# A change to a kernel

A Trainium2 kernel in Tile for eight cores. Each change is traced through the code before it is run; then its result is given, and at the end why.

## The inputs

From the reference program:

~~~python
kernel_name = 'mk_prb_d2_jaxref_r8_ee9512'
~~~

The reference program's inputs, by name, type and shape, before any split over the cores:

~~~text
L0_attn_x: bfloat16 [8, 512, 128]
L0_attn_kernel: bfloat16 [3, 16, 128, 64]
L0_attn_WO: bfloat16 [1, 1024, 128]
L0_ffn_W_r: bfloat16 [128, 128]
L0_ffn_W_k: bfloat16 [128, 128]
L0_ffn_W_v: bfloat16 [128, 128]
L0_ffn_mu_r: bfloat16 [128]
L0_ffn_mu_k: bfloat16 [128]
L1_attn_Wq: bfloat16 [256, 128]
L1_attn_Wk: bfloat16 [256, 128]
L1_attn_Wv: bfloat16 [128, 128]
L1_attn_Wo: bfloat16 [128, 128]
L1_attn_gamma: bfloat16 [16]
L1_attn_beta: bfloat16 [16]
L1_ffn_router_w: bfloat16 [8, 128]
L1_ffn_w1: bfloat16 [8, 128, 512]
L1_ffn_b1: bfloat16 [8, 512]
L1_ffn_w2: bfloat16 [8, 512, 128]
L1_ffn_b2: bfloat16 [8, 128]
~~~

## The kernel

This version passes the check below.

~~~python
import concourse.bass as bass
import concourse.tile as tile
from concourse import mybir
from concourse.masks import make_identity
F32 = mybir.dt.float32
BF = mybir.dt.bfloat16
I32 = mybir.dt.int32
ALU = mybir.AluOpType
ACT = mybir.ActivationFunctionType
AX = mybir.AxisListType
ET = mybir.EngineType
S = 512
C = 128
H0 = 16
D0 = 64
E = 8
HID = 512
CAP = 129
ROUNDS = 7
GUARD = 40.0
FORCE_SAFE = False
def input_shard_spec():
    return {"L0_attn_x": (("core_a", "core_b", "hbm"), None, None)}
class Plan:
    def __init__(self, slots, start, given):
        self.ops, self.slots, self.start, self.given = [], dict(slots), dict(start), dict(given)
    def op(self, eng, dur, fn, needs=(), gives=(), alloc=None, frees=None):
        self.ops.append(dict(eng=eng, dur=dur, fn=fn, needs=tuple(needs), gives=tuple(gives), alloc=alloc, frees=frees, i=len(self.ops)))
    def run(self):
        ops = self.ops
        maker = {t: o for o in ops for t in o["gives"]}
        users = {}
        for o in ops:
            for t in o["needs"]:
                assert t in maker or t in self.given, t
                users.setdefault(t, []).append(o)
        prio = {}
        def rank(o):
            if o["i"] not in prio:
                prio[o["i"]] = o["dur"] + max([rank(u) + 0.2 for t in o["gives"] for u in users.get(t, [])], default=0.0)
            return prio[o["i"]]
        for o in ops:
            rank(o)
        done = {t: (v, None) for t, v in self.given.items()}
        free = dict(self.start)
        avail = {c: [0.0] * n for c, n in self.slots.items()}
        held = {}
        left = list(ops)
        order = []
        while left:
            best = None
            for o in left:
                if any(t not in done for t in o["needs"]):
                    continue
                t0 = free[o["eng"]]
                for t in o["needs"]:
                    w, e = done[t]
                    t0 = max(t0, w + (0.13 if e == o["eng"] else 0.2))
                if o["alloc"]:
                    a = avail[o["alloc"][0]]
                    if not a:
                        continue
                    t0 = max(t0, min(a))
                key = (round(t0, 1), -prio[o["i"]], o["i"])
                if best is None or key < best[0]:
                    best = (key, t0, o)
            assert best is not None, [o["gives"] for o in left]
            _, t0, o = best
            left.remove(o)
            end = t0 + o["dur"]
            free[o["eng"]] = end
            if o["alloc"]:
                a = avail[o["alloc"][0]]
                a.remove(min(a))
                held[o["alloc"][1]] = o["alloc"][0]
            if o["frees"]:
                avail[held.pop(o["frees"])].append(end + 0.2)
            for t in o["gives"]:
                done[t] = (end, o["eng"])
            order.append((t0, o["i"], o))
        order.sort(key=lambda x: x[:2])
        return [o for _, _, o in order]
def kernel(tc, ins, outs):
    nc = tc.nc
    out = outs[0]
    x_in = ins["L0_attn_x"]
    V, A, T, G = nc.vector, nc.scalar, nc.tensor, nc.gpsimd
    with (
        tc.sbuf_pool(name="const", bufs=1) as cp,
        tc.sbuf_pool(name="work", bufs=2) as wp,
        tc.psum_pool(name="psA", bufs=2) as psA,
        tc.psum_pool(name="psM", bufs=4) as psM,
    ):
        def mm():
            return psM.tile([128, 512], F32, name="mm", tag="mm")
        def mmb():
            return psM.tile([128, 512], BF, name="mmb", tag="mm")
        def big():
            return psA.tile([128, 2, 512], F32, name="sc", tag="sc")
        def flat(ap):
            return ap.rearrange("p a b -> p (a b)")
        def col(i, base=0):
            lo_ = base + 256 * (i // 2) + i % 2
            return slice(lo_, lo_ + 255, 2)
        def paired(ap):
            return ap.rearrange("c (h p t) -> c h t p", h=2, t=2)
        x_sb = cp.tile([128, 4, C], BF, name="x_sb")
        ker = ins["L0_attn_kernel"]
        wq = cp.tile([128, H0, D0], BF, name="wq")
        wk = cp.tile([128, H0, D0], BF, name="wk")
        wv = cp.tile([128, H0, D0], BF, name="wv")
        kv = [ker[i].rearrange("h m d -> m h d") for i in range(3)]
        HG = 4
        nc.sync.dma_start(out=x_sb[:].rearrange("p (h t) c -> p h (t c)", h=2), in_=x_in[0].rearrange("(h p t) c -> p h (t c)", h=2, t=2))
        nc.scalar.dma_start(out=wq[:, 0:HG], in_=kv[0][:, 0:HG])
        nc.sync.dma_start(out=wk[:, 0:HG], in_=kv[1][:, 0:HG])
        nc.scalar.dma_start(out=wq[:, HG:], in_=kv[0][:, HG:])
        nc.sync.dma_start(out=wk[:, HG:], in_=kv[1][:, HG:])
        nc.sync.dma_start(out=wv[:, 0:8], in_=kv[2][:, 0:8])
        nc.sync.dma_start(out=wv[:, 8:16], in_=kv[2][:, 8:16])
        wsm = cp.tile([128, 3, C], BF, name="wsm")
        for i, n in enumerate(["L0_ffn_W_r", "L0_ffn_W_k", "L0_ffn_W_v"]):
            nc.sync.dma_start(out=wsm[:, i, :], in_=ins[n][:, :])
        rows = cp.tile([1, 2 * C + 32], BF, name="rows")
        wo0 = cp.tile([128, 8, C], BF, name="wo0")
        wo_v = ins["L0_attn_WO"][0].rearrange("(d j hh) m -> hh d j m", j=8, hh=2)
        for hh in range(2):
            nc.sync.dma_start(out=wo0[64 * hh:64 * hh + 64, :, :], in_=wo_v[hh])
        w1qk = cp.tile([128, 4, C], BF, name="w1qk")
        nc.sync.dma_start(out=w1qk[:, 0:2, :], in_=ins["L1_attn_Wq"].rearrange("(i p) c -> p i c", p=128))
        nc.sync.dma_start(out=w1qk[:, 2:4, :], in_=ins["L1_attn_Wk"].rearrange("(i p) c -> p i c", p=128))
        w1vo = cp.tile([128, 2, C], BF, name="w1vo")
        nc.sync.dma_start(out=w1vo[:, 0, :], in_=ins["L1_attn_Wv"][:, :])
        nc.sync.dma_start(out=w1vo[:, 1, :], in_=ins["L1_attn_Wo"][:, :])
        rw = cp.tile([E, C], BF, name="rw")
        nc.sync.dma_start(out=rw[:], in_=ins["L1_ffn_router_w"][:, :])
        w1 = cp.tile([128, E, HID], BF, name="w1")
        hT = cp.tile([128, E, 4, S], BF, name="hT")
        w1b = hT[:].rearrange("p e k s -> p (e k s)")[:, 0:E * HID].rearrange("p (e h) -> p e h", e=E)
        w1_v = ins["L1_ffn_w1"].rearrange("e d h -> d e h")
        nc.sync.dma_start(out=w1[:], in_=w1_v)
        nc.sync.dma_start(out=w1b, in_=w1_v[127:128].to_broadcast([128, E, HID]))
        w2 = cp.tile([128, E, 4, C], BF, name="w2")
        nc.sync.dma_start(out=w2[:], in_=ins["L1_ffn_w2"].rearrange("e (k p) d -> p e k d", p=128))
        b2p = cp.tile([128, C], BF, name="b2p")
        ms = tc.manual_schedule(engines={ET.PE, ET.Activation, ET.DVE, ET.Pool})
        ms.__enter__()
        ident = cp.tile([128, 128], BF, name="ident")
        make_identity(nc, ident[:])
        nhalf = cp.tile([128, 4], F32, name="nhalf")
        G.memset(nhalf[:], -0.5)
        dum = cp.tile([1, 1], F32, name="dum")
        G.memset(dum[:], 0.0)
        onesf = cp.tile([128, 128], F32, name="onesf")
        G.memset(onesf[:], 1.0)
        xnT = cp.tile([128, S + 2], BF, name="xnT")
        G.memset(xnT[:, 0:2], 0.0)
        ones1 = cp.tile([1, 1], BF, name="ones1")
        identf = cp.tile([128, 128], F32, name="identf")
        bd = cp.tile([128, 8, 16], BF, name="bd")
        bdf = flat(bd[:])
        cent = cp.tile([128, 128], BF, name="cent")
        par = cp.tile([128, 2], F32, name="par")
        wide = cp.tile([128, 8], F32, name="wide")
        jst = cp.tile([128, ROUNDS], F32, name="jst")
        jv = cp.tile([128, 1], F32, name="jv")
        ii = cp.tile([128, 1], I32, name="ii")
        m127 = cp.tile([128, 2], F32, name="m127")
        G.memset(bd[:], 1.0)
        G.affine_select(out=bd[:], in_=bd[:], pattern=[[-16, 8], [0, 16]], compare_op=ALU.is_ge, fill=0.0, base=0, channel_multiplier=1)
        G.affine_select(out=bd[:], in_=bd[:], pattern=[[16, 8], [0, 16]], compare_op=ALU.is_ge, fill=0.0, base=15, channel_multiplier=-1)
        G.iota(ii[:], pattern=[[0, 1]], base=0, channel_multiplier=1)
        ssq = cp.tile([128, 2, 2], F32, name="ssq")
        safe = cp.tile([128, 3], F32, name="safe")
        lim = -1.0 if FORCE_SAFE else 2.0 * GUARD * 65536.0 / 128.0
        def sumsq(grp):
            hs = slice(0, HG) if grp == 0 else slice(HG, H0)
            n = (HG if grp == 0 else H0 - HG) * D0
            for i, w in enumerate([wq, wk]):
                junk = wp.tile([128, 1024], BF, name="junk", tag="junk")
                A.activation(out=junk[:, 0:n], in_=flat(w[:, hs]), func=ACT.Square, accum_out=ssq[:, grp, i:i + 1])
        def guard(grp):
            p = mm()
            for i in range(2):
                T.matmul(p[:, 0:1], lhsT=onesf[:], rhs=ssq[:, grp, i:i + 1], start=(i == 0), stop=(i == 1))
            V.tensor_scalar(out=safe[:, grp:grp + 1], in0=p[:, 0:1], scalar1=lim, scalar2=None, op0=ALU.is_lt)
        def both():
            V.tensor_tensor(out=safe[:, 2:3], in0=safe[:, 0:1], in1=safe[:, 1:2], op=ALU.mult)
        sumsq(0)
        def ln_stats(src, n, pow_now=True):
            st = wp.tile([128, 4, 6], F32, name="st")
            mv = wp.tile([128, 4, 2], F32, name="mv")
            for t in range(n):
                V.bn_stats(out=st[:, t, :], in_=src[t])
            for t in range(n):
                V.bn_aggr(out=mv[:, t, :], in_=st[:, t, :])
            ve = wp.tile([128, 4], F32, name="ve")
            V.tensor_scalar(out=ve[:, 0:n], in0=mv[:, 0:n, 1], scalar1=1e-5, scalar2=None, op0=ALU.add)
            rs = wp.tile([128, 4], F32, name="rs")
            if not pow_now:
                return mv, rs, ve
            G.tensor_tensor(out=rs[:, 0:n], in0=ve[:, 0:n], in1=nhalf[:, 0:n], op=ALU.pow)
            return mv, rs
        def ln_apply(src, n, mv, rs, xn):
            for t in range(n):
                V.tensor_scalar(out=xn[:, t, :], in0=src[t], scalar1=mv[:, t, 0:1], scalar2=rs[:, t:t + 1], op0=ALU.subtract, op1=ALU.mult)
        wqs = cp.tile([128, H0, D0], BF, name="wqs")
        def fold_q(grp, eng):
            hs = slice(0, HG) if grp == 0 else slice(HG, H0)
            eng.tensor_scalar(out=flat(wqs[:, hs]), in0=flat(wq[:, hs]), scalar1=safe[:, grp:grp + 1], scalar2=None, op0=ALU.mult)
        def dve_consts():
            V.scalar_tensor_tensor(out=cent[:], in0=bdf, scalar=-1.0 / 16, in1=ident[:], op0=ALU.mult, op1=ALU.add)
            V.tensor_copy(out=wide[:], in_=bd[:, :, 0])
            for o in range(2):
                V.tensor_reduce(out=par[:, o:o + 1], in_=wide[:, o:8:2], axis=AX.X, op=ALU.add)
            V.tensor_scalar(out=ii[:], in0=ii[:], scalar1=15, scalar2=None, op0=ALU.bitwise_and)
            V.tensor_copy(out=jv[:], in_=ii[:])
            V.tensor_scalar(out=jv[:], in0=jv[:], scalar1=1.0, scalar2=None, op0=ALU.add)
            for r in range(ROUNDS):
                V.tensor_scalar(out=jst[:, r:r + 1], in0=jv[:], scalar1=float(16.0 ** -(r + 1)), scalar2=None, op0=ALU.mult)
        src0 = [x_sb[:, t, :] for t in range(4)]
        mv0, rs0 = ln_stats(src0, 4)
        dve_consts()
        guard(0)
        fold_q(0, V)
        nc.gpsimd.dma_start(out=rows[:, 0:C], in_=ins["L0_ffn_mu_r"][None, :])
        nc.gpsimd.dma_start(out=rows[:, C:2 * C], in_=ins["L0_ffn_mu_k"][None, :])
        nc.gpsimd.dma_start(out=rows[:, 2 * C:2 * C + 16], in_=ins["L1_attn_gamma"][None, :])
        nc.gpsimd.dma_start(out=rows[:, 2 * C + 16:2 * C + 32], in_=ins["L1_attn_beta"][None, :])
        xn = cp.tile([128, 4, C], BF, name="xn0")
        ln_apply(src0, 4, mv0, rs0, xn)
        sumsq(1)
        tp = mmb()
        for t in range(4):
            T.transpose(tp[:, 128 * t:128 * t + 128], xn[:, t, :], ident[:])
        V.tensor_copy(out=paired(xnT[:, 2:2 + S]), in_=tp[:].rearrange("c (h t p) -> c h t p", h=2, t=2))
        xcur = xnT[:, 2:2 + S]
        SC = 1.0 / (D0 * D0 * H0)
        v_sb = cp.tile([128, 4, H0, D0 + 1], BF, name="v_sb")
        G.memset(v_sb[:, :, :, D0:D0 + 1], 1.0)
        qT = cp.tile([128, 8, S], BF, name="qT")
        kT = cp.tile([128, 8, S], BF, name="kT")
        attnT = cp.tile([128, 8, S], BF, name="attnT")
        pend = []
        later = []
        def projq(j):
            p = mm()
            T.matmul(p[:], lhsT=flat(wqs[:, 2 * j:2 * j + 2, :]), rhs=xcur, start=True, stop=True)
            pend.append(lambda: V.tensor_copy(out=qT[:, j, :], in_=p[:]))
        def projk(j):
            p = mm()
            T.matmul(p[:], lhsT=flat(wk[:, 2 * j:2 * j + 2, :]), rhs=xcur, start=True, stop=True)
            pend.append(lambda: (A.copy if j < 2 else V.tensor_copy)(out=kT[:, j, :], in_=p[:]))
        def projv(half, kt):
            p = mm()
            T.matmul(p[:], lhsT=xnT[:, 2 + 128 * kt:2 + 128 * kt + 128], rhs=flat(wv[:, 8 * half:8 * half + 8, :]), start=True, stop=True)
            pend.append(lambda: V.tensor_copy(out=v_sb[:, kt, 8 * half:8 * half + 8, 0:D0], in_=p[:].rearrange("p (a b) -> p a b", a=8)))
        def copies():
            while pend:
                pend.pop(0)()
        units = [(j, h) for j in range(4) for h in range(2)] + [(j, 0) for j in range(4, 8)] + [(j, 1) for j in range(4, 8)]
        eTs, aps, scs = {}, {}, {}
        def score(u, c):
            j, half = units[u]
            sc = big()
            for w in range(2):
                kt = 2 * c + w
                for hh in range(2):
                    lo = 64 * hh
                    T.matmul(sc[:, hh, 256 * w:256 * w + 256], lhsT=kT[lo:lo + 64, j, 128 * kt:128 * kt + 128], rhs=qT[lo:lo + 64, j, 256 * half:256 * half + 256], start=True, stop=True)
            scs[u, c] = sc
        def expo(u, c):
            if c == 0:
                eTs[u] = wp.tile([128, 2, 2, 512], BF, name="eT", tag="eT", bufs=3)
            A.activation(out=eTs[u][:, c], in_=scs.pop((u, c))[:], func=ACT.Exp, scale=SC)
        xt = {}
        def av_pe(u):
            j, half = units[u]
            eT = eTs.pop(u)
            a = mm()
            xt[u] = a
            for hh in range(2):
                for qt in range(2):
                    o = 65 * (2 * hh + qt)
                    for kt in range(4):
                        lo = 256 * (kt % 2) + 128 * qt
                        T.matmul(a[:, o:o + 65], lhsT=eT[:, kt // 2, hh, lo:lo + 128], rhs=v_sb[:, kt, 2 * j + hh, :], start=(kt == 0), stop=(kt == 3))
        def av_norm(u):
            av4 = xt[u][:, 0:260].rearrange("p (h q c) -> p h q c", h=2, q=2)
            rec = wp.tile([128, 2, 2], F32, name="rec", tag="rec")
            V.reciprocal(out=rec[:], in_=av4[:, :, :, D0])
            ap = wp.tile([128, 2, 2 * D0], BF, name="ap", tag="ap", bufs=3)
            V.tensor_tensor(out=ap[:].rearrange("p q (h d) -> p h q d", h=2), in0=av4[:, :, :, 0:D0], in1=rec[:].unsqueeze(3).to_broadcast([128, 2, 2, D0]), op=ALU.mult)
            aps[u] = ap
        tps = {}
        def tp_pe(u):
            ap = aps.pop(u)
            t_ = mmb()[:, 0:256]
            for q in range(2):
                T.transpose(t_[:, 128 * q:128 * q + 128], ap[:, q, :], ident[:])
            tps[u] = t_
        def tp_copy(u):
            j, half = units[u]
            V.tensor_copy(out=attnT[:, j, 256 * half:256 * half + 256], in_=tps.pop(u))
        xr = cp.tile([128, 4, C], F32, name="xr")
        v1 = cp.tile([128, 4, 16, 9], BF, name="v1")
        wos = cp.tile([128, 8, C], BF, name="wos")
        def fold_o():
            G.tensor_scalar(out=flat(wos[:]), in0=flat(wo0[:]), scalar1=safe[:, 2:3], scalar2=None, op0=ALU.mult)
        def pool_consts():
            G.memset(ones1[:], 1.0)
            G.tensor_copy(out=xr[:], in_=x_sb[:])
            make_identity(nc, identf[:])
            G.memset(m127[:], 1.0)
            G.affine_select(out=m127[:, 0:1], in_=m127[:, 0:1], pattern=[[0, 1]], compare_op=ALU.is_ge, fill=0.0, base=126, channel_multiplier=-1)
            G.affine_select(out=m127[:, 1:2], in_=m127[:, 1:2], pattern=[[0, 1]], compare_op=ALU.is_ge, fill=0.0, base=-127, channel_multiplier=1)
            G.memset(v1[:, :, :, 8:9], 1.0)
            G.memset(b2p[:], 0.0)
            for e in range(E):
                nc.gpsimd.dma_start(out=b2p[16 * e:16 * e + 1, :], in_=ins["L1_ffn_b2"][e:e + 1, :])
            for e in range(E):
                G.tensor_tensor(out=w1[:, e, :], in0=w1[:, e, :], in1=w1b[:, e, :], op=ALU.subtract)
            nc.gpsimd.dma_start(out=w1[127:128, :, :], in_=ins["L1_ffn_b1"][None, :, :])
        cols = cp.tile([128, 4], F32, name="cols")
        grow = cp.tile([1, 2, 8, 16], BF, name="grow")
        gb = cp.tile([128, 2, 2], F32, name="gb")
        om = cp.tile([128, 2], F32, name="om")
        mur, muk, gam, bet = (cols[:, i:i + 1] for i in range(4))
        def columns():
            for i in range(2):
                V.tensor_copy(out=grow[:, i], in_=rows[:, 2 * C + 16 * i:2 * C + 16 * i + 16].unsqueeze(1).to_broadcast([1, 8, 16]))
            p = mm()
            for i, r in enumerate([rows[:, 0:C], rows[:, C:2 * C], flat(grow[:, 0]), flat(grow[:, 1])]):
                T.matmul(p[:, i:i + 1], lhsT=r, rhs=ones1[:], start=True, stop=True)
            V.tensor_copy(out=cols[:], in_=p[:, 0:4])
            for o in range(2):
                V.tensor_scalar(out=gb[:, o, :], in0=cols[:, 2:4], scalar1=par[:, o:o + 1], scalar2=None, op0=ALU.mult)
            V.tensor_scalar(out=om[:], in0=cols[:, 0:2], scalar1=-1.0, scalar2=1.0, op0=ALU.mult, op1=ALU.add)
        wrT = cp.tile([128, 2, C], BF, name="wrT")
        wkT = cp.tile([128, 2, C], BF, name="wkT")
        wvT = cp.tile([128, C], BF, name="wvT")
        def ffn_weights():
            t_ = mmb()
            for i in range(3):
                T.transpose(t_[:, 128 * i:128 * i + 128], wsm[:, i, :], ident[:])
            for i, (mu, w) in enumerate([(mur, wrT), (muk, wkT)]):
                V.tensor_scalar(out=w[:, 0, :], in0=t_[:, 128 * i:128 * i + 128], scalar1=mu, scalar2=None, op0=ALU.mult)
                V.tensor_scalar(out=w[:, 1, :], in0=t_[:, 128 * i:128 * i + 128], scalar1=om[:, i:i + 1], scalar2=None, op0=ALU.mult)
            V.tensor_scalar(out=wvT[:], in0=t_[:, 256:384], scalar1=0.5, scalar2=None, op0=ALU.mult)
        th = cp.tile([128, 512], F32, name="th")
        kr = cp.tile([128, 512], BF, name="kr")
        ka = cp.tile([128, 512], BF, name="ka")
        resid = cp.tile([128, 512], F32, name="resid")
        def ffn_r():
            zp = mm()
            for t in range(4):
                T.matmul(zp[:, 128 * t:128 * t + 128], lhsT=xnT[:, col(t, 2)], rhs=wrT[:, 0, :], start=True, stop=False)
                T.matmul(zp[:, 128 * t:128 * t + 128], lhsT=xnT[:, col(t, 1)], rhs=wrT[:, 1, :], start=False, stop=True)
            later.append(lambda: A.activation(out=th[:], in_=zp[:], func=ACT.Tanh, scale=0.5))
        def ffn_k():
            kp = mm()
            T.matmul(kp[:], lhsT=wkT[:, 0, :], rhs=xcur, start=True, stop=False)
            T.matmul(kp[:], lhsT=wkT[:, 1, :], rhs=xnT[:, 1:1 + S], start=False, stop=True)
            V.tensor_scalar(out=kr[:], in0=kp[:], scalar1=0.0, scalar2=None, op0=ALU.max)
            G.tensor_tensor(out=ka[:], in0=kr[:], in1=kr[:], op=ALU.mult)
        def ffn_v():
            vp = mm()
            for t in range(4):
                T.matmul(vp[:, 128 * t:128 * t + 128], lhsT=ka[:, col(t)], rhs=wvT[:], start=True, stop=True)
            V.scalar_tensor_tensor(out=resid[:], in0=th[:], scalar=1.0, in1=vp[:], op0=ALU.add, op1=ALU.mult)
        w1qkT = cp.tile([128, 4 * C], BF, name="w1qkT")
        wvo = cp.tile([128, 264], BF, name="wvo")
        def l1_weights_a():
            p = mm()
            for i in range(4):
                T.matmul(p[:, 128 * i:128 * i + 128], lhsT=w1qk[:, i, :], rhs=cent[:], start=True, stop=True)
            V.tensor_copy(out=w1qkT[:], in_=p[:])
        def l1_weights_b():
            t_ = mmb()
            for i in range(2):
                T.transpose(t_[:, 128 * i:128 * i + 128], w1vo[:, i, :], ident[:])
            T.transpose(t_[:, 256:264], rw[:], ident[0:8, 0:8])
            V.tensor_copy(out=wvo[:], in_=t_[:, 0:264])
        flag = cp.tile([1, 1], I32, name="flag")
        def set_flag():
            V.tensor_scalar(out=flag[:], in0=safe[0:1, 2:3], scalar1=-1.0, scalar2=1.0, op0=ALU.mult, op1=ALU.add)
        def fallback(fv):
            wqf = wq[:].rearrange("p a b -> p (a b)")
            wkf = wk[:].rearrange("p a b -> p (a b)")
            wof = wo0[:].rearrange("p a b -> p (a b)")
            xrf = xr[:].rearrange("p a b -> p (a b)")
            with tc.If(fv == 1, preferred_fallthrough_block=False):
                xp = wp.tile([128, 2, 2, 128], BF, name="xp", bufs=1)
                V.tensor_copy(out=xp[:], in_=paired(xcur))
                with tc.For_i(0, 8 * 128, 128) as woff, tc.For_i(0, S, 128) as toff:
                    ws = wp.tile([128, 4, 128], BF, name="ws", bufs=1)
                    for i, w in enumerate([wqf, wkf, wof]):
                        V.tensor_copy(out=ws[:, i, :], in_=w[:, bass.ds(woff, 128)])
                    xs = wp.tile([128, 128], BF, name="xs", bufs=1)
                    V.tensor_copy(out=xs[:], in_=xp[:].rearrange("c h t p -> c (h t p)")[:, bass.ds(toff, 128)])
                    vs = wp.tile([128, 4, 2 * (D0 + 1)], BF, name="vs", bufs=1)
                    V.tensor_copy(out=vs[:], in_=v_sb[:].rearrange("p k h c -> p k (h c)")[:, :, bass.ds((woff // 128) * (2 * (D0 + 1)), 2 * (D0 + 1))])
                    p = mm()
                    T.matmul(p[:], lhsT=ws[:, 1, :], rhs=xcur, start=True, stop=True)
                    ks = wp.tile([128, S], BF, name="ks", bufs=1)
                    V.tensor_copy(out=ks[:], in_=p[:])
                    p = mm()
                    T.matmul(p[:, 0:128], lhsT=ws[:, 0, :], rhs=xs[:], start=True, stop=True)
                    qs = wp.tile([128, 128], BF, name="qs", bufs=1)
                    V.tensor_copy(out=qs[:], in_=p[:, 0:128])
                    aps_ = wp.tile([128, 2 * D0], BF, name="aps", bufs=1)
                    for hh in range(2):
                        lo_ = 64 * hh
                        sc = mm()
                        T.matmul(sc[:], lhsT=qs[lo_:lo_ + 64, :], rhs=ks[lo_:lo_ + 64, :], start=True, stop=True)
                        mx = wp.tile([128, 1], F32, name="mx", bufs=1)
                        V.tensor_reduce(out=mx[:], in_=sc[:], axis=AX.X, op=ALU.max)
                        V.tensor_scalar(out=mx[:], in0=mx[:], scalar1=-SC, scalar2=None, op0=ALU.mult)
                        pe = wp.tile([128, S], BF, name="pe", bufs=1)
                        A.activation(out=pe[:], in_=sc[:], func=ACT.Exp, scale=SC, bias=mx[:])
                        tp_ = mmb()
                        for kt in range(4):
                            T.transpose(tp_[:, 128 * kt:128 * kt + 128], pe[:, 128 * kt:128 * kt + 128], ident[:])
                        pT = wp.tile([128, S], BF, name="pT", bufs=1)
                        V.tensor_copy(out=pT[:], in_=tp_[:])
                        a_ = mm()
                        for kt in range(4):
                            T.matmul(a_[:, 0:65], lhsT=pT[:, 128 * kt:128 * kt + 128], rhs=vs[:, kt, 65 * hh:65 * hh + 65], start=(kt == 0), stop=(kt == 3))
                        rec = wp.tile([128, 1], F32, name="recs", bufs=1)
                        V.reciprocal(out=rec[:], in_=a_[:, 64:65])
                        V.tensor_scalar(out=aps_[:, lo_:lo_ + 64], in0=a_[:, 0:64], scalar1=rec[:], scalar2=None, op0=ALU.mult)
                    tp_ = mmb()
                    T.transpose(tp_[:, 0:128], aps_[:], ident[:])
                    aT = wp.tile([128, 128], BF, name="aT", bufs=1)
                    V.tensor_copy(out=aT[:], in_=tp_[:, 0:128])
                    p = mm()
                    T.matmul(p[:, 0:128], lhsT=aT[:], rhs=ws[:, 2, :], start=True, stop=True)
                    V.tensor_tensor(out=xrf[:, bass.ds(toff, 128)], in0=xrf[:, bass.ds(toff, 128)], in1=p[:, 0:128], op=ALU.add)
        x1 = cp.tile([128, 4, C], F32, name="x1")
        x2T = cp.tile([128, S], BF, name="x2T")
        x2o = cp.tile([128, S], BF, name="x2o")
        xn2 = cp.tile([128, 4, C], BF, name="xn2")
        pr = cp.tile([128, S], F32, name="pr")
        qn = cp.tile([128, 2, 2, S], BF, name="qn")
        kn = cp.tile([128, 2, S], BF, name="kn")
        yat = cp.tile([128, 4, 128], BF, name="yat")
        yT = cp.tile([128, S], BF, name="yT")
        lnst = {}
        def cs(h):
            return slice(256 * h, 256 * h + 256)
        def base(h):
            G.tensor_tensor(out=flat(xr[:, 2 * h:2 * h + 2]), in0=resid[:, cs(h)], in1=flat(xr[:, 2 * h:2 * h + 2]), op=ALU.add)
        wop = {}
        def wo_mm(h, js):
            if h not in wop:
                wop[h] = mm()
            op = wop[h]
            for t in range(2):
                for j in js:
                    T.matmul(op[:, 128 * t:128 * t + 128], lhsT=attnT[:, j, col(2 * h + t)], rhs=wos[:, j, :], start=(j == 0 and t == 0), stop=(j == 7 and t == 1))
        def wo_add(h):
            V.tensor_tensor(out=flat(x1[:, 2 * h:2 * h + 2]), in0=flat(xr[:, 2 * h:2 * h + 2]), in1=wop[h][:, 0:256], op=ALU.add)
            lnst[h] = ln_stats([x1[:, 2 * h + t, :] for t in range(2)], 2, pow_now=h == 0)
        def l1_norm(h):
            ln_apply([x1[:, 2 * h + t, :] for t in range(2)], 2, *lnst[h][:2], xn2[:, 2 * h:2 * h + 2])
        def ln_pow(h):
            _, rs, ve = lnst[h]
            G.tensor_tensor(out=rs[:, 0:2], in0=ve[:, 0:2], in1=nhalf[:, 0:2], op=ALU.pow)
        def x2_pe(h):
            t_ = mmb()
            for t in range(2):
                T.transpose(t_[:, 128 * t:128 * t + 128], xn2[:, 2 * h + t, :], ident[:])
            return t_
        def x2_dve(h, w, t_):
            tv = t_[:, 0:256].rearrange("c (t p) -> c t p", t=2)
            if w == "T":
                V.tensor_copy(out=x2T[:, cs(h)].rearrange("c (p t) -> c t p", t=2), in_=tv)
            else:
                V.tensor_scalar(out=x2o[:, cs(h)].rearrange("c (p t) -> c t p", t=2), in0=tv, scalar1=m127[:, 0:1], scalar2=m127[:, 1:2], op0=ALU.mult, op1=ALU.add)
        lgs = []
        def router_pe():
            lp = mm()
            for t in range(4):
                T.matmul(lp[:, 8 * t:8 * t + 8], lhsT=x2T[:, 128 * t:128 * t + 128], rhs=wvo[:, 256:264], start=True, stop=True)
            return lp
        def router_max(lp):
            lpv = lp[:, 0:32].rearrange("p (t e) -> p t e", t=4)
            mx4 = wp.tile([128, 4], F32, name="mx4")
            V.tensor_reduce(out=mx4[:], in_=lpv, axis=AX.X, op=ALU.max)
            lg = wp.tile([128, 4, E], F32, name="lg")
            V.tensor_tensor(out=lg[:], in0=lpv, in1=mx4[:].unsqueeze(2).to_broadcast([128, 4, E]), op=ALU.subtract)
            lgs.append(lg)
        def router_tanh():
            A.activation(out=lgs[0][:], in_=lgs[0][:], func=ACT.Tanh, scale=0.5)
        def l1_router2():
            lg = lgs[0]
            rd = wp.tile([128, 4, E], F32, name="rd")
            V.tensor_scalar(out=rd[:], in0=lg[:], scalar1=-1.0, scalar2=1.0, op0=ALU.mult, op1=ALU.add)
            V.reciprocal(out=rd[:], in_=rd[:])
            V.scalar_tensor_tensor(out=lg[:], in0=lg[:], scalar=1.0, in1=rd[:], op0=ALU.add, op1=ALU.mult)
            sm = wp.tile([128, 4], F32, name="sm")
            V.tensor_reduce(out=sm[:], in_=lg[:], axis=AX.X, op=ALU.add)
            V.reciprocal(out=sm[:], in_=sm[:])
            prb = wp.tile([128, 4, E, 16], F32, name="prb")
            V.tensor_tensor(out=prb[:], in0=lg[:].unsqueeze(3).to_broadcast([128, 4, E, 16]), in1=sm[:].unsqueeze(2).unsqueeze(3).to_broadcast([128, 4, E, 16]), op=ALU.mult)
            lgs.append(prb)
        def pr_pe():
            prb = lgs[1]
            pp = mm()
            for t in range(4):
                T.transpose(pp[:, 128 * t:128 * t + 128], flat(prb[:, t]), identf[:])
            return pp
        qsq = cp.tile([128, 2, 2, 512], BF, name="qsq")
        qkn = cp.tile([128, 2, 2, 512], BF, name="qkn")
        va = cp.tile([128, 2, 64], F32, name="va")
        yy = cp.tile([128, 2, 64], F32, name="yy")
        t1 = cp.tile([128, 2, 64], F32, name="t1")
        def qk_pe(h, t):
            p = mm()
            c0 = 256 * h + 128 * t
            T.matmul(p[:], lhsT=x2T[:, c0:c0 + 128], rhs=w1qkT[:], start=True, stop=True)
            return p
        def qk_sq(h, t, p):
            A.activation(out=qsq[:, h, t], in_=p[:], func=ACT.Square, scale=0.25)
        def qk_red(h, t):
            V.tensor_reduce(out=va[:, h, 32 * t:32 * t + 32], in_=qsq[:, h, t].rearrange("p (g f) -> p g f", f=16), axis=AX.X, op=ALU.add)
        def qk_seed(h):
            V.tensor_scalar(out=va[:, h], in0=va[:, h], scalar1=1e-5, scalar2=None, op0=ALU.add)
            V.tensor_scalar(out=t1[:, h].bitcast(I32), in0=va[:, h].bitcast(I32), scalar1=1, scalar2=None, op0=ALU.arith_shift_right)
        def qk_newton(h):
            y_, t_, v_ = yy[:, h], t1[:, h], va[:, h]
            G.tensor_scalar(out=y_.bitcast(I32), in0=t_.bitcast(I32), scalar1=-1.0, scalar2=float(0x5F3759DF), op0=ALU.mult, op1=ALU.add)
            for _ in range(2):
                G.tensor_tensor(out=t_, in0=y_, in1=y_, op=ALU.mult)
                G.tensor_tensor(out=t_, in0=t_, in1=v_, op=ALU.mult)
                G.tensor_scalar(out=t_, in0=t_, scalar1=-0.5, scalar2=1.5, op0=ALU.mult, op1=ALU.add)
                G.tensor_tensor(out=y_, in0=y_, in1=t_, op=ALU.mult)
        def qk_norm(h, t, p):
            V.tensor_tensor(out=qkn[:, h, t].rearrange("p (g f) -> p g f", f=16), in0=p[:].rearrange("p (g f) -> p g f", f=16), in1=yy[:, h, 32 * t:32 * t + 32].unsqueeze(2).to_broadcast([128, 32, 16]), op=ALU.mult)
        def qk_tr(h, z):
            t_ = mmb()
            tv = t_[:].rearrange("p (i t c) -> p i t c", i=2, t=2)
            for i in range(2):
                for t in range(2):
                    T.transpose(tv[:, i, t, :], qkn[:, h, t, 256 * z + 128 * i:256 * z + 128 * i + 128], ident[:])
            return t_
        def qk_aff(h, z, t_):
            tf = t_[:].rearrange("p (i c) -> p i c", i=2)
            if z == 0:
                for o in range(2):
                    V.tensor_scalar(out=qn[:, :, o, cs(h)], in0=tf, scalar1=gb[:, o, 0:1], scalar2=gb[:, o, 1:2], op0=ALU.mult, op1=ALU.add)
            else:
                V.tensor_scalar(out=kn[:, :, cs(h)], in0=tf, scalar1=gam, scalar2=bet, op0=ALU.mult, op1=ALU.add)
        def v_pe(h):
            p = mm()
            for t in range(2):
                T.matmul(p[:, 128 * t:128 * t + 128], lhsT=x2T[:, 256 * h + 128 * t:256 * h + 128 * t + 128], rhs=wvo[:, 0:128], start=True, stop=True)
            return p
        def v_dve(h, p):
            V.tensor_copy(out=v1[:, 2 * h:2 * h + 2, :, 0:8], in_=p[:, 0:256].rearrange("p (t n d) -> p t n d", t=2, n=16))
        def expert_pe(e, h):
            p = big()
            pv = p[:].rearrange("p a (b c) -> p (a b) c", b=2)
            for k in range(4):
                T.matmul(pv[:, k, :], lhsT=w1[:, e, 128 * k:128 * k + 128], rhs=x2o[:, cs(h)], start=True, stop=True)
            return pv
        def expert_act(e, h, pv):
            A.activation(out=hT[:, e, :, cs(h)], in_=pv, func=ACT.Gelu)
        sqs = {}
        def sq_pe(h, hf, gp, kind):
            t0 = 2 * h
            if kind == "d":
                n, blocks = 256, [(0, t0, t0, 1), (128, t0 + 1, t0 + 1, 1)]
            elif kind == "l":
                n, blocks = 128, [(0, t0, t0 + 1, 1)]
            else:
                n, blocks = 256, [(0, kind, t0, 2)]
            p = big()
            for o in range(2):
                for col, st, q0, nq in blocks:
                    for w in range(2):
                        r0 = 32 * (2 * gp + w)
                        T.matmul(p[:, w, o * n + col:o * n + col + 128 * nq], lhsT=kn[r0:r0 + 32, hf, 128 * st:128 * st + 128], rhs=qn[r0:r0 + 32, hf, o, 128 * q0:128 * (q0 + nq)], start=True, stop=True)
            return p
        def sq_act(h, hf, gp, kind, p):
            n = 128 if kind == "l" else 256
            s_ = wp.tile([128, 2, 2, n], BF, name="s%s" % kind, tag="s%s" % kind, bufs=3)
            A.activation(out=s_[:].rearrange("p a b c -> p a (b c)"), in_=p[:, :, 0:2 * n], func=ACT.Square, scale=0.25)
            sqs[h, hf, gp, kind] = s_
        def sq_mask(h, hf, gp):
            sv = sqs[h, hf, gp, "d"][:].rearrange("p a b (t c) -> p (a b t) c", c=128)
            G.affine_select(out=sv, in_=sv, pattern=[[0, 8], [1, 128]], compare_op=ALU.is_ge, fill=0.0, base=0, channel_multiplier=-1)
        def sqav(h, hf, gp, a):
            t0 = 2 * h
            d, l_ = sqs[h, hf, gp, "d"], sqs[h, hf, gp, "l"]
            for w in range(2):
                for o in range(2):
                    hd = 8 * hf + 2 * (2 * gp + w) + o
                    for t in range(2):
                        for st in range(t0 + t + 1):
                            if st < t0:
                                l = sqs[h, hf, gp, st][:, w, o, 128 * t:128 * t + 128]
                            elif st == t0 + t:
                                l = d[:, w, o, 128 * t:128 * t + 128]
                            else:
                                l = l_[:, w, o, :]
                            T.matmul(a[:, t, hd, :], lhsT=l, rhs=v1[:, st, hd, :], start=(st == 0), stop=(st == t0 + t))
        def avtile():
            return mm()[:, 0:288].rearrange("p (t n c) -> p t n c", t=2, n=16)
        def attn_norm(h, a):
            den = wp.tile([128, 2, 16], F32, name="den")
            V.tensor_scalar(out=den[:], in0=a[:, :, :, 8], scalar1=1e-5, scalar2=None, op0=ALU.add)
            V.reciprocal(out=den[:], in_=den[:])
            V.tensor_tensor(out=yat[:, 2 * h:2 * h + 2].rearrange("p t (n d) -> p t n d", d=8), in0=a[:, :, :, 0:8], in1=den[:].unsqueeze(3).to_broadcast([128, 2, 16, 8]), op=ALU.mult)
        def yt_pe(h):
            t_ = mmb()
            for t in range(2):
                T.transpose(t_[:, 128 * t:128 * t + 128], yat[:, 2 * h + t], ident[:])
            return t_
        def yt_dve(h, t_):
            V.tensor_copy(out=yT[:, cs(h)], in_=t_[:, 0:256])
        lo = cp.tile([128, 1], F32, name="lo")
        thr = cp.tile([128, 1], F32, name="thr")
        cmpj = cp.tile([128, S], BF, name="cmpj")
        def search_cmp(r):
            t_ = jst[:, 0:1] if r == 0 else thr[:]
            cnt = wp.tile([128, 1], F32, name="cnt")
            V.tensor_scalar(out=cmpj[:], in0=pr[:], scalar1=t_, scalar2=0.0, op0=ALU.is_ge, op1=ALU.add, accum_out=cnt[:])
            ind = wp.tile([128, 1], BF, name="ind", bufs=ROUNDS)
            V.tensor_scalar(out=ind[:], in0=cnt[:], scalar1=float(CAP) - 0.5, scalar2=float(16.0 ** -(r + 1)), op0=ALU.is_ge, op1=ALU.mult)
            return ind
        def search_pe(r, n, inds):
            for i in range(r + 1):
                T.matmul(n[:, r:r + 1], lhsT=bdf, rhs=inds[i][:], start=(i == 0), stop=(i == r))
        def search_upd(r, n):
            if r + 1 < ROUNDS:
                V.tensor_tensor(out=thr[:], in0=n[:, r:r + 1], in1=jst[:, r + 1:r + 2], op=ALU.add)
            else:
                V.tensor_copy(out=lo[:], in_=n[:, r:r + 1])
        gT = cp.tile([128, S], BF, name="gT")
        gt = cp.tile([128, 4, E], F32, name="gt")
        def gates_g():
            V.scalar_tensor_tensor(out=gT[:], in0=pr[:], scalar=lo[:], in1=pr[:], op0=ALU.is_ge, op1=ALU.mult)
        def gates_pe():
            t_ = mmb()
            for t in range(4):
                T.transpose(t_[:, 128 * t:128 * t + 128], gT[:, col(t)], ident[:])
            return t_
        def gates_dve(t_):
            V.tensor_copy(out=gt[:], in_=t_[:].rearrange("p (t e j) -> p t e j", t=4, e=8)[:, :, :, 0])
        mine = cp.tile([128, 4, C], BF, name="mine")
        def ao_pe(h):
            p = mm()
            for t in range(2):
                T.matmul(p[:, 128 * t:128 * t + 128], lhsT=yT[:, col(2 * h + t)], rhs=wvo[:, 128:256], start=True, stop=False)
                T.matmul(p[:, 128 * t:128 * t + 128], lhsT=gT[:, col(2 * h + t)], rhs=b2p[:], start=False, stop=True)
            return p
        def ao_dve(h, p):
            x1h = flat(x1[:, 2 * h:2 * h + 2])
            V.tensor_tensor(out=x1h, in0=p[:, 0:256], in1=x1h, op=ALU.add)
        def y_pe(h, e):
            p = mm()
            for t in range(2):
                for k in range(4):
                    T.matmul(p[:, 128 * t:128 * t + 128], lhsT=hT[:, e, k, col(2 * h + t)], rhs=w2[:, e, k, :], start=(k == 0), stop=(k == 3))
            return p
        def y_dve(h, e, p):
            for t in range(2):
                dst = mine if e == E - 1 else x1
                V.scalar_tensor_tensor(out=dst[:, 2 * h + t, :], in0=p[:, 128 * t:128 * t + 128], scalar=gt[:, 2 * h + t, e:e + 1], in1=x1[:, 2 * h + t, :], op0=ALU.mult, op1=ALU.add)
        def gather(h, eng):
            every = cp.tile([128, 8, 2 * C], BF, name="every%d" % h)
            with tc.collective(replica_groups=[list(range(8))], shared_outs=[every[:]], sems=1) as cc:
                (recv,) = cc.sems
                cc.remote_dma_broadcast_einops(every[:], flat(mine[:, 2 * h:2 * h + 2]), remote_sem=recv, repeat="R p f -> S p R f")
                cc.wait_inc(recv, 16, acquire=[every[:]])
            ov = out.rearrange("r (h p t) c -> h p r (t c)", h=2, t=2)[h]
            for r in range(0, 8, 2):
                eng(r).dma_start(out=ov[:, r:r + 2], in_=every[:, r:r + 2])
        for j in range(2):
            projq(j)
            projk(j)
        copies()
        score(0, 0)
        score(0, 1)
        for kt in range(2):
            projv(0, kt)
        copies()
        def guard1():
            guard(1)
            both()
            set_flag()
            fold_q(1, G)
            pool_consts()
        def q(j):
            return lambda: projq(j)
        def k(j):
            return lambda: projk(j)
        def v(kt):
            return lambda: projv(1, kt)
        def x2a():
            p = x2_pe(0)
            pend.append(lambda: x2_dve(0, "o", p))
            pend.append(lambda: x2_dve(0, "T", p))
        fills = {
            0: [lambda: projv(0, 2), lambda: projv(0, 3)],
            1: [q(2)],
            2: [k(2), v(0)],
            3: [q(3), columns],
            4: [k(3), v(1)],
            5: [q(4), v(2)],
            6: [k(4), q(5)],
            7: [k(5), v(3)],
            8: [q(6), k(6)],
            9: [q(7), k(7)],
            10: [ffn_weights, fold_o],
            11: [ffn_k, l1_weights_a],
            12: [ffn_r, lambda: wo_mm(0, range(0, 3))],
            13: [ffn_v, lambda: base(0), lambda: base(1), lambda: wo_mm(0, range(3, 7))],
            14: [l1_weights_b],
        }
        for u in range(16):
            if u == 12:
                fv = nc.values_load(flag[0:1, 0:1], min_val=0, max_val=1)
                fallback(fv)
            expo(u, 0)
            if u > 0:
                score(u, 1)
            expo(u, 1)
            while later:
                later.pop()()
            if u == 14:
                wo_mm(0, range(7, 8))
                wo_add(0)
            if u == 15:
                l1_norm(0)
                x2a()
                copies()
            if u == 1:
                score(2, 0)
            if u > 0:
                av_pe(u - 1)
            if u != 1 and u + 1 < 16:
                score(u + 1, 0)
            for f in fills.get(u, []):
                f()
            if u >= 2:
                tp_pe(u - 2)
            if u >= 1:
                av_norm(u - 1)
            copies()
            if u == 0:
                guard1()
            if u >= 2:
                tp_copy(u - 2)
        A.activation(out=dum[:], in_=dum[:], func=ACT.Gelu)
        P = Plan(
            slots={"mm": 4, "big": 2},
            start={"PE": 0.6, "ACT": 1.9, "DVE": 1.4, "POOL": 0.0},
            given={"exp15": 1.9, "ap14": 1.2, "x2T0": 1.0, "x2o0": 1.0},
        )
        st = {}
        def pe(dur, fn, **k):
            P.op("PE", dur, fn, **k)
        def act(dur, fn, **k):
            P.op("ACT", dur, fn, **k)
        def dve(dur, fn, **k):
            P.op("DVE", dur, fn, **k)
        def pool(dur, fn, **k):
            P.op("POOL", dur, fn, **k)
        def put(key, fn):
            def f():
                st[key] = fn()
            return f
        pe(0.25, put("x2", lambda: x2_pe(1)), needs=["xn2_1"], gives=["x2p"], alloc=("mm", "x2"))
        dve(0.2, lambda: x2_dve(1, "T", st["x2"]), needs=["x2p"], gives=["x2T1"])
        dve(0.32, lambda: x2_dve(1, "o", st["x2"]), needs=["x2p", "x2T1"], gives=["x2o1"], frees="x2")
        pe(0.55, lambda: av_pe(15), needs=["exp15"], gives=["avp"], alloc=("mm", "av"))
        dve(0.56, lambda: av_norm(15), needs=["avp"], gives=["ap15"], frees="av")
        for u in (14, 15):
            pe(0.14, lambda u=u: tp_pe(u), needs=["ap%d" % u], gives=["tpp%d" % u], alloc=("mm", "tp%d" % u))
            dve(0.2, lambda u=u: tp_copy(u), needs=["tpp%d" % u], gives=["at%d" % u], frees="tp%d" % u)
        pe(0.95, lambda: wo_mm(1, range(7)), needs=["at14"], gives=["woa"], alloc=("mm", "wo"))
        pe(0.15, lambda: wo_mm(1, range(7, 8)), needs=["woa", "at15"], gives=["wob"])
        dve(1.3, lambda: wo_add(1), needs=["wob"], gives=["st1"], frees="wo")
        pool(0.66, lambda: ln_pow(1), needs=["st1"], gives=["rs1"])
        dve(0.52, lambda: l1_norm(1), needs=["rs1"], gives=["xn2_1"])
        pe(0.1, put("lp", lambda: router_pe()), needs=["x2T0", "x2T1"], gives=["lpp"], alloc=("mm", "lp"))
        dve(0.35, lambda: router_max(st["lp"]), needs=["lpp"], gives=["lg"], frees="lp")
        act(0.12, lambda: router_tanh(), needs=["lg"], gives=["tnh"])
        dve(1.85, lambda: l1_router2(), needs=["tnh"], gives=["prb"])
        pe(0.6, put("pp", lambda: pr_pe()), needs=["prb"], gives=["ppp"], alloc=("mm", "pp"))
        dve(0.6, lambda: V.tensor_copy(out=pr[:], in_=st["pp"][:]), needs=["ppp"], gives=["thr0"], frees="pp")
        for r in range(ROUNDS):
            dve(0.86, put(("ind", r), lambda r=r: search_cmp(r)), needs=["thr%d" % r], gives=["ind%d" % r])
            def sp(r=r):
                if r == 0:
                    st["n"] = mm()
                search_pe(r, st["n"], [st["ind", i] for i in range(r + 1)])
            pe(0.03, sp, needs=["ind%d" % r], gives=["n%d" % r], alloc=("mm", "n") if r == 0 else None)
            dve(0.1, lambda r=r: search_upd(r, st["n"]), needs=["n%d" % r], gives=["thr%d" % (r + 1)], frees="n" if r == ROUNDS - 1 else None)
        dve(0.66, lambda: gates_g(), needs=["thr%d" % ROUNDS], gives=["gT"])
        pe(0.3, put("gp", lambda: gates_pe()), needs=["gT"], gives=["gtp"], alloc=("mm", "gp"))
        dve(0.1, lambda: gates_dve(st["gp"]), needs=["gtp"], gives=["gt"], frees="gp")
        for h in range(2):
            for t in range(2):
                pe(0.35, put(("qk", h, t), lambda h=h, t=t: qk_pe(h, t)), needs=["x2T%d" % h], gives=["qkp%d%d" % (h, t)], alloc=("mm", "qk%d%d" % (h, t)))
                act(0.48, lambda h=h, t=t: qk_sq(h, t, st["qk", h, t]), needs=["qkp%d%d" % (h, t)], gives=["sq%d%d" % (h, t)])
                dve(0.6, lambda h=h, t=t: qk_red(h, t), needs=["sq%d%d" % (h, t)], gives=["va%d%d" % (h, t)])
            dve(0.46, lambda h=h: qk_seed(h), needs=["va%d0" % h, "va%d1" % h], gives=["seed%d" % h])
            pool(2.9, lambda h=h: qk_newton(h), needs=["seed%d" % h], gives=["yy%d" % h])
            for t in range(2):
                dve(0.6, lambda h=h, t=t: qk_norm(h, t, st["qk", h, t]), needs=["yy%d" % h], gives=["qkn%d%d" % (h, t)], frees="qk%d%d" % (h, t))
            for z in range(2):
                pe(0.4, put(("qo", h, z), lambda h=h, z=z: qk_tr(h, z)), needs=["qkn%d0" % h, "qkn%d1" % h], gives=["qop%d%d" % (h, z)], alloc=("mm", "qo%d%d" % (h, z)))
                dve(0.92 if z == 0 else 0.46, lambda h=h, z=z: qk_aff(h, z, st["qo", h, z]), needs=["qop%d%d" % (h, z)], gives=["qo%d%d" % (h, z)], frees="qo%d%d" % (h, z))
            pe(0.15, put(("v", h), lambda h=h: v_pe(h)), needs=["x2T%d" % h], gives=["vp%d" % h], alloc=("mm", "v%d" % h))
            dve(0.33, lambda h=h: v_dve(h, st["v", h]), needs=["vp%d" % h], gives=["v%d" % h], frees="v%d" % h)
        for h in range(2):
            for e in range(E):
                k_ = "%d_%d" % (h, e)
                pe(0.6, put(("g", h, e), lambda h=h, e=e: expert_pe(e, h)), needs=["x2o%d" % h], gives=["gp" + k_], alloc=("big", "g" + k_))
                act(0.91, lambda h=h, e=e: expert_act(e, h, st["g", h, e]), needs=["gp" + k_], gives=["ge" + k_], frees="g" + k_)
        blocks = [(hf, gp) for hf in range(2) for gp in range(2)]
        for h in range(2):
            kinds = ["d"] + list(range(2 * h)) + ["l"]
            for i, b in enumerate(blocks):
                kd = ["qo%d0" % h, "qo%d1" % h] + (["qo01"] if h else [])
                if h:
                    kd.append("sqav0_%d" % i)
                for kind in kinds:
                    n_ = "%d_%d_%s" % (h, i, kind)
                    pe(0.35 if kind == "l" else 0.6, put(("s", h, b, kind), lambda h=h, b=b, kind=kind: sq_pe(h, *b, kind)), needs=kd if kind in ("d", "l") or h == 0 else kd, gives=["sp" + n_], alloc=("big", "s" + n_))
                    act(0.48 if kind == "l" else 0.91, lambda h=h, b=b, kind=kind: sq_act(h, *b, kind, st["s", h, b, kind]), needs=["sp" + n_], gives=["sa" + n_], frees="s" + n_)
                pool(1.04, lambda h=h, b=b: sq_mask(h, *b), needs=["sa%d_%d_d" % (h, i)], gives=["sm%d_%d" % (h, i)])
                def av_f(h=h, b=b, i=i):
                    if i == 0:
                        st["a", h] = avtile()
                    sqav(h, *b, st["a", h])
                pe(0.4 if h == 0 else 0.85, av_f, needs=["sm%d_%d" % (h, i), "v0", "v%d" % h] + ["sa%d_%d_%s" % (h, i, k) for k in kinds] + (["sqav%d_%d" % (h, i - 1)] if i else []), gives=["sqav%d_%d" % (h, i)], alloc=("mm", "a%d" % h) if i == 0 else None)
            dve(0.97, lambda h=h: attn_norm(h, st["a", h]), needs=["sqav%d_3" % h], gives=["yat%d" % h], frees="a%d" % h)
            pe(0.2, put(("yt", h), lambda h=h: yt_pe(h)), needs=["yat%d" % h], gives=["ytp%d" % h], alloc=("mm", "yt%d" % h))
            dve(0.2, lambda h=h: yt_dve(h, st["yt", h]), needs=["ytp%d" % h], gives=["yT%d" % h], frees="yt%d" % h)
            pe(0.3, put(("ao", h), lambda h=h: ao_pe(h)), needs=["yT%d" % h, "gT"], gives=["aop%d" % h], alloc=("mm", "ao%d" % h))
            dve(0.34, lambda h=h: ao_dve(h, st["ao", h]), needs=["aop%d" % h], gives=["ao%d" % h], frees="ao%d" % h)
            for e in range(E):
                k_ = "%d_%d" % (h, e)
                pe(0.65, put(("y", h, e), lambda h=h, e=e: y_pe(h, e)), needs=["ge" + k_, "gt"], gives=["yp" + k_], alloc=("mm", "y" + k_))
                dve(0.53, lambda h=h, e=e: y_dve(h, e, st["y", h, e]), needs=["yp" + k_] + (["ao%d" % h] + ["y%d_%d" % (h, q_) for q_ in range(E - 1)] if e == E - 1 else []), gives=["y" + k_], frees="y" + k_)
        pool(3.0, lambda: gather(0, lambda r: nc.sync), needs=["y0_7"], gives=["out0"])
        for o in P.run():
            o["fn"]()
        gather(1, lambda r: nc.scalar if r % 4 else nc.sync)
        ms.__exit__(None, None, None)
~~~

## The check

Each version is built for the chip and then run in the instruction-level simulator with its race detector on. The run must end, and the outputs must be finite and agree with the reference within bounds. A version can fail by a data race, a semaphore race, a deadlock, NaN or inf, wrong values, a read of memory that it has not written, or a refusal by the build. The simulator fills memory that was never written with NaN and refuses most reads of bytes that still belong to an earlier tile. Tile gives a tile its slot at its first write; tiles of one tag take their slots in the order in which the code first writes them, while other ready work may be reordered; a deadlock over slots is found when the kernel is built.

## Change 1, to the kernel above

~~~diff
--- before.py
+++ after.py
@@ -714,13 +714,13 @@
             8: [q(6), k(6)],
             9: [q(7), k(7)],
             10: [ffn_weights, fold_o],
-            11: [ffn_k, l1_weights_a],
-            12: [ffn_r, lambda: wo_mm(0, range(0, 3))],
-            13: [ffn_v, lambda: base(0), lambda: base(1), lambda: wo_mm(0, range(3, 7))],
+            11: [ffn_r, ffn_k],
+            12: [ffn_v, lambda: base(0), lambda: base(1), lambda: wo_mm(0, range(0, 3))],
+            13: [l1_weights_a, lambda: wo_mm(0, range(3, 7))],
             14: [l1_weights_b],
         }
         for u in range(16):
-            if u == 12:
+            if u == 11:
                 fv = nc.values_load(flag[0:1, 0:1], min_val=0, max_val=1)
                 fallback(fv)
             expo(u, 0)
@@ -742,16 +742,19 @@
                 av_pe(u - 1)
             if u != 1 and u + 1 < 16:
                 score(u + 1, 0)
+            if u >= 12:
+                tp_pe(u - 2)
+                tp_copy(u - 2)
             for f in fills.get(u, []):
                 f()
-            if u >= 2:
+            if 2 <= u < 12:
                 tp_pe(u - 2)
             if u >= 1:
                 av_norm(u - 1)
             copies()
             if u == 0:
                 guard1()
-            if u >= 2:
+            if 2 <= u < 12:
                 tp_copy(u - 2)
         A.activation(out=dum[:], in_=dum[:], func=ACT.Gelu)
         P = Plan(
~~~

### Trace

1. The diff, hunk by hunk.
- Fills: `ffn_r` moves from 12 to 11 and now precedes `ffn_k`. `ffn_v`, `base(0)`, `base(1)` move from 13 to 12. `l1_weights_a` moves from 11 to 13. `wo_mm(0, range(0, 3))` stays at 12 and `wo_mm(0, range(3, 7))` stays at 13. Touched: PSUM tag `mm`, `th`, `kr`, `ka`, `resid`, `xr`, `w1qkT`.
- The fallback is placed at `u == 11` instead of 12. It touches `flag`, `xr`, `v_sb`, `mm` and its own `wp` tiles.
- For `u >= 12`, `tp_pe(u - 2)` and `tp_copy(u - 2)` come before the fills. The old places are limited to `2 <= u < 12`.
- No new tile, shape, operand or pool size appears. SBUF and PSUM totals do not change.

2. `ffn_r` at 11: are its weights written? It reads `wrT[:, 0, :]` and `wrT[:, 1, :]`. These are written by the `V.tensor_scalar` pair in `ffn_weights`, in fills[10]. That needs `mur`, `muk` and `om` from `columns`, in fills[3]. `xnT` is complete before the loop: columns 0 and 1 by `G.memset`, the rest by the paired copy. `col(0, 1)` is slice(1, 256, 2) and `col(3, 2)` is slice(259, 514, 2), the last index 513, inside S + 2 = 514. Every byte has its writer earlier in the code.

3. `th`: does the tanh precede its reader? `ffn_r` appends `A.activation(out=th[:], in_=zp[:], func=ACT.Tanh, scale=0.5)` to `later` at u=11, after that trip's drain of `later`. The next drain, `while later: later.pop()()`, stands in u=12 after `expo(12, 1)` and before the fills. `ffn_v` in fills[12] then reads `th`. The traced dependence is a true write before a read. The other operand, `ka`, comes from `ffn_k` at 11, on Pool after the DVE write of `kr`. `wkT` and `wvT` come from `ffn_weights` at 10. `ffn_v` therefore finds all three.

4. `mm` slots: can four be exhausted in a way that no later release can cure? The test is whether a tile that still has accessors later in the code fills the fourth slot at some first write.
- Start of u=11: `a9` was read by `av_norm(9)` at u=10, the `ffn_weights` tile was read, and the tile of unit 8 was copied. None is live; `pend` is empty.
- u=11: `a10` (1 live), `zp` (2), `kp` (3, closed by the `kr` instruction before the next tile), then the tile of unit 9. If `kp` still held its bank that would be the fourth, which fits. `av_norm(10)` closes `a10` and `tp_copy(9)` closes the transpose tile. Only `zp` goes on.
- u=12: tanh closes `zp` before `av_pe(11)`. Then `a11`, the tile of unit 10 (copied at once), `vp` (closed by the `resid` instruction), and the tile of `wop[0]`. At most two are pending, plus banks whose release waits only on earlier instructions. `av_norm(11)` closes `a11`.
- u=13: `wop[0]`, `a12`, the tile of unit 11 (copied at once), the `l1_weights_a` tile (copied at once). At most three are pending.
- u=14: `wo_mm(0, range(7, 8))` and `wo_add(0)` close `wop[0]` before `av_pe(13)`.
- u=15: the `x2a` tile is closed by `copies()`, then `a14` and the tile of unit 13.

Under strict rotation the successors are also harmless: `a11` follows `a10`, the unit 10 tile follows `zp`, `vp` follows `kp`, `wop[0]` follows the unit 9 tile, and `a13` follows `wop[0]`. Each predecessor's last reader stands earlier in the code. No wait points forward, so no cycle closes here.

5. The moved transposes: does each find its `ap`, and is each unit done once? At u=12, `tp_pe(10)` pops `aps[10]`, put there by `av_norm(10)` in u=11. At u=15 it pops `aps[13]`, from u=14. Units 0 to 9 take the old branch (u = 2..11) and units 10 to 13 the new one. Units 14 and 15 stay in the Plan. In the new branch `tps` is filled and popped in consecutive lines. Tag `ap` has `bufs=3`; at most two are live before `av_norm(u - 1)` takes another. The sequence is complete without repetition.

6. `wo_mm` reads `attnT`. For h=0, `col(0)` and `col(1)` lie in 0..255, the half-0 columns. Half 0 of j = 0..3 is units 0, 2, 4, 6; of j = 4..7 it is units 8, 9, 10, 11. fills[12] takes j 0..2, copied long before. fills[13] takes j 3..6, whose last is unit 10, copied at u=12. u=14 takes j=7, unit 11, copied by `tp_copy(11)` at u=13. `wos` comes from `fold_o` at 10.

The accumulation flag is `start=(j == 0 and t == 0)`: one clear at u=12. The Trainium skill, on the PSUM page, says that such a matmul clears the whole bank's written bits and that later ones overwrite where clear and add where set. Columns 128..255 (t=1) thus overwrite at j=0 and add afterwards. The bank belongs to one tile from u=12 to u=14, so no intervening transpose or start clears it. The sum stands.

7. The fallback at 11: is something it reads not yet written? `v_sb` columns 0..63 are finished by `v(3)` in fills[7] and its `copies()`; the ones column is set before the loop. `xcur`, `wq`, `wk`, `wo0` and `ident` are early. `xr` is filled by `G.tensor_copy(out=xr[:], in_=x_sb[:])` in `pool_consts`, called by `guard1` at u=0, as is `set_flag`. Both `base` calls are now at 12, still after the fallback, so `xr` receives the fallback's additions first and then `resid`; the operands are additive in any case. With none of the `mm` tiles open at that point, its own tiles have four banks. What is open across it is `sc` for (11, 0), `eT` of unit 10 and `aps[9]`. None shares a tag with a tile of the fallback. `zp` and `wop[0]` both begin after it. The branch sees complete inputs.

8. PSUM conflicts: could tanh on ACT meet a PE write in one bank? `zp` is a tile of its own and its next tenant waits on its release. The four `zp` groups share a bank, each closed before the next `start=True`, which clears bits and not data. The `tp_copy`, `resid` and `kr` reads are likewise on separate banks with traced dependences. No unordered pair appears.

9. `l1_weights_a` at 13 reads `w1qk` (DMA) and `cent` (`dve_consts`) and writes `w1qkT`, first read by `qk_pe` in the Plan after the loop. `ffn_k` before or after `ffn_r` shares only reads of `xnT`. `base` on Pool reads `resid`, written by DVE just above it in fills[12]; `wo_add(0)` at u=14 reads the resulting `xr`. Each order is kept.

10. Weighing: the edit permutes work whose producers all remain earlier in the code, and slot pressure does not rise past four. The riskiest new access is `ffn_v` reading `th` at u=12, closed by the `later` drain ahead of the fills. Next comes `zp`, held across the trip boundary and closed by the same line before `av_pe(11)` needs a bank. The forecast is that the version passes.

Verdict before the run: it passes the check (chance of passing: 90 in 100).

### Result

The version passed the check.

## Why change 1 passed

A near version deadlocked:

~~~text
concourse.bass_interp.DeadlockException: Deadlock detected!
Tile mm_893 (needed by I-858, BassTileConditionalBlock from kernel.py::392) is waiting for a slot of tag 'mm' (without tag= or offset=, a tile's tag is its name) of pool 'psM' (bufs=4); only 1 of that tag's slots is held (by mm_822), but this control-flow block can't start until as many are free as its body uses.
If the tiles on a line above must be live at the same time, raise bufs= for their tag or give some of them another tag.
Core 0, ins I-954, InstActivation from kernel.py::275 deadlocked waiting for instruction I-858, BassTileConditionalBlock from kernel.py::392 to start in instruction I-954
[cut]
~~~

From that version to this one:

~~~diff
--- before.py
+++ after.py
@@ -721,5 +721,5 @@
         }
         for u in range(16):
-            if u == 12:
+            if u == 11:
                 fv = nc.values_load(flag[0:1, 0:1], min_val=0, max_val=1)
                 fallback(fv)
~~~

The place that could most easily have broken is `zp`, the PSUM tile of tag `mm` that `ffn_r` fills in `fills[11]`. Its only reader, the `Tanh`, is put in `later` and drained in trip 12, after `expo(12, 1)`. `zp` therefore stays live over the trip boundary.

The near version placed the fallback at `u == 12`, between that write and that read. The message gives the rule: the control-flow block "can't start until as many are free as its body uses", and one slot of `mm` was held, by `mm_822`. The waiting `InstActivation` I-954 waits for block I-858. The message does not name `mm_822`, but `zp` is the only `mm` tile written before the block and read after it. I-954 is not the `Tanh`: its line 275 lies 117 lines above the block's line 392, which is the `Exp` of `expo`, and `expo(12, 0)` and `expo(12, 1)` stand between the block and the `Tanh`. The block needs the slot, the slot needs the `Tanh`, and under `tc.manual_schedule`, with `ET.Activation` listed, the `Tanh` stays behind the block: a cycle.

`if u == 11:` prevents it. The block now stands before `fills[11]`, so `zp` is not yet written. At that point `a9`, the `ffn_weights` tile and the transpose tile of unit 8 have all had their last reader, and `pend` is empty, so no `mm` tile has a reader after the block. The passing kernel was protected differently: `ffn_r` stood in `fills[12]`, after the block.

On a chip. No chip run of this version is shown, and a pass in the simulator leaves that open.

The trace in hindsight. Step 7 decided it: none of the `mm` tiles is open at the fallback, and "`zp` and `wop[0]` both begin after it". Step 4 supports it with the list of tiles at the start of trip 11, which recounts correctly, as do the rotation and the unit numbers of steps 5 and 6. What the trace left unsaid is that the block claims its slots as a whole before starting; it counted four free banks without saying that one bank whose last reader stands behind the block would already be fatal. The pass settles, for the simulator, the open points on `th`, `wop[0]` and the moved transposes.

To carry over. When a change moves producers or a control-flow block in a Tile kernel, list the tiles of each tag the block uses that are written before it and read after it. One such tile can stop the block from starting when its body needs all the tag's slots.
